# A change to a kernel

A Trainium2 kernel in Tile. Each change is traced through the code before it is run; then its result is given, and at the end why.

## The inputs

From the reference program:

~~~python
kernel_name = 'mk_sandwich_d1_jaxref_r4_da72ca'
_drawn_inputs = setup_inputs
def setup_inputs(seed: int=0):
    np.random.seed(seed)
    _w = jnp.asarray
    def _L0_attn_setup():
        import jax, jax.numpy as jnp
        import numpy as np
        DIM = 256
        DIM_HEAD = 64
        HEADS = DIM // DIM_HEAD
        B, N = (2, 512)
        LN_EPS = 1e-05
        RMS_EPS = 1e-08
        def _rmsnorm(x, gamma):
            d = x.shape[-1]
            norm = jnp.linalg.norm(x, axis=-1, keepdims=True) * d ** (-0.5)
            return x / jnp.maximum(norm, RMS_EPS) * gamma
        def _layernorm(x, gamma, beta):
            mu = jnp.mean(x, axis=-1, keepdims=True)
            var = jnp.var(x, axis=-1, keepdims=True)
            return (x - mu) * jax.lax.rsqrt(var + LN_EPS) * gamma + beta
        key = jax.random.key(seed)
        ks = jax.random.split(key, 8)
        s = DIM ** (-0.5)
        return {'x': jax.random.normal(ks[0], (B, N, DIM), dtype=jnp.float32), 'ln_gamma': jnp.ones((DIM,), jnp.float32), 'ln_beta': jnp.zeros((DIM,), jnp.float32), 'q_gamma': jnp.ones((DIM_HEAD,), jnp.float32), 'k_gamma': jnp.ones((DIM_HEAD,), jnp.float32), 'w_q': jax.random.normal(ks[1], (DIM, DIM), jnp.float32) * s, 'w_k': jax.random.normal(ks[2], (DIM, DIM), jnp.float32) * s, 'w_v': jax.random.normal(ks[3], (DIM, DIM), jnp.float32) * s, 'w_o': jax.random.normal(ks[4], (DIM, DIM), jnp.float32) * s, 'b_o': jnp.zeros((DIM,), jnp.float32)}
    _L0_attn_in = _L0_attn_setup()
    def _L0_ffn_setup():
        import jax, jax.numpy as jnp
        import numpy as np
        B, S, H, E = (2, 2048, 256, 8)
        SCALE = 0.5
        key = jax.random.key(seed)
        k1, k2 = jax.random.split(key)
        x = jax.random.normal(k1, (B, S, H), dtype=jnp.float32)
        gate_w = jax.random.normal(k2, (E, H), dtype=jnp.float32) * 0.02
        coeff = SCALE * (1.0 + 0.05 * jnp.arange(E, dtype=jnp.float32))
        expert_w = coeff[:, None, None] * jnp.eye(H, dtype=jnp.float32)
        return {'x': x, 'gate_w': gate_w, 'expert_w': expert_w}
    _L0_ffn_in = _L0_ffn_setup()
    _d = {'L0_attn_x': _L0_attn_in['x'], 'L0_attn_ln_gamma': _L0_attn_in['ln_gamma'], 'L0_attn_ln_beta': _L0_attn_in['ln_beta'], 'L0_attn_q_gamma': _L0_attn_in['q_gamma'], 'L0_attn_k_gamma': _L0_attn_in['k_gamma'], 'L0_attn_w_q': _L0_attn_in['w_q'], 'L0_attn_w_k': _L0_attn_in['w_k'], 'L0_attn_w_v': _L0_attn_in['w_v'], 'L0_attn_w_o': _L0_attn_in['w_o'], 'L0_attn_b_o': _L0_attn_in['b_o'], 'L0_ffn_gate_w': _L0_ffn_in['gate_w'], 'L0_ffn_expert_w': _L0_ffn_in['expert_w']}
    _x0 = _d['L0_attn_x']
    _d['L0_attn_x'] = jax.random.normal(jax.random.fold_in(jax.random.key(seed), 1), (2, 2048, 256), dtype=_x0.dtype)
    del _x0
    return _d
def setup_inputs(seed=0):
    import zlib
    import numpy as np
    out = dict(_drawn_inputs(seed))
    spreads = {'L0_attn_ln_gamma': (1.0, 0.2),
     'L0_attn_ln_beta': (0.0, 0.1),
     'L0_attn_q_gamma': (1.0, 0.2),
     'L0_attn_k_gamma': (1.0, 0.2),
     'L0_attn_b_o': (0.0, 0.1)}
    factors = {}
    for name, (base, spread) in spreads.items():
        noise = np.random.default_rng([zlib.crc32(name.encode()), seed]).standard_normal(out[name].shape)
        drawn = base * np.exp(spread * noise) if base else spread * noise
        out[name] = jnp.asarray(drawn.astype(out[name].dtype))
    for name, factor in factors.items():
        out[name] = (out[name] * factor).astype(out[name].dtype)
    return out
~~~

## The kernel

This version passes the check below. Parts that the changes do not touch are left out, as marked.

~~~python
from contextlib import ExitStack
from typing import NamedTuple
import concourse.bass as bass
import concourse.tile as tile
from concourse import mybir
from concourse.masks import make_identity, make_upper_triangular
from concourse._compat import with_exitstack
F32 = mybir.dt.float32
I32 = mybir.dt.int32
U32 = mybir.dt.uint32
AF = mybir.ActivationFunctionType
ALU = mybir.AluOpType
# ... lines 13 to 17 left out
def kernel_body(
    ctx: ExitStack,
    tc: tile.TileContext,
    x: bass.AP,
    ln_gamma: bass.AP,
    ln_beta: bass.AP,
    q_gamma: bass.AP,
    k_gamma: bass.AP,
    w_q: bass.AP,
    w_k: bass.AP,
    w_v: bass.AP,
    w_o: bass.AP,
    b_o: bass.AP,
    gate_w: bass.AP,
    expert_w: bass.AP,
    out: bass.AP,
):
    nc = tc.nc
    P = 128
    B, N, D = x.shape
    E = gate_w.shape[0]
    DH = q_gamma.shape[0]
    H = D // DH
    NCH = D // P
    NT = N // P
    NTT = B * NT
    KB = 512
    NKB = N // KB
    QT4 = KB // P
    XG = 4
    HP = P // DH
    const = ctx.enter_context(tc.tile_pool(name="const", bufs=1))
    store = ctx.enter_context(tc.tile_pool(name="store", bufs=1))
# ... lines 51 to 78 left out
    early = ctx.enter_context(ExitStack())
    raw = early.enter_context(tc.tile_pool(name="raw_w", bufs=2))
# ... lines 81 to 88 left out
    half = const.tile([P, 1], F32, tag="half", name="half")
    nc.gpsimd.memset(half, 0.5)
# ... lines 91 to 97 left out
    for r in range(HP):
# ... lines 99 to 113 left out
    nc.gpsimd.tensor_tensor(bound, gmx2, half, ALU.pow)
# ... lines 115 to 120 left out
    def turn_weight(w, pt, dst, copy=nc.vector.tensor_copy):
        for ic in range(NCH):
            for oc in range(NCH):
                nc.tensor.transpose(
                    pt[:, ic * NCH + oc, :], w[:, oc, ic * P : (ic + 1) * P], ident
                )
        copy(dst, pt.rearrange("p (i o) c -> p i (o c)", i=NCH))
    psum_w = early.enter_context(
        tc.tile_pool(name="psum_w", bufs=2, space=bass.MemoryType.PSUM)
    )
    idle = psum_w.tile([P, P], F32, tag="idle", name="idle", bufs=1)
    for _ in range(18):
        nc.tensor.transpose(idle, ident, ident)
    for i, (w, name) in enumerate(((wq_raw, "pt_wq"), (wk_raw, "pt_wk"))):
        pt = psum_w.tile([P, KB // P, P], F32, tag="ps_w", name=name)
        turn_weight(w, pt, wqkT[:, :, i, :], nc.scalar.copy)
    early.close()
    def turn_gate(pt):
        for ic in range(NCH):
            nc.tensor.transpose(
                pt[:, ic, :E], gate_raw[:, ic * P : (ic + 1) * P], ident[:E, :E]
            )
        nc.vector.tensor_copy(gateT, pt[:, :NCH, :E])
    def choose(small, pg, t, pick=None):
# ... lines 145 to 147 left out
        nc.vector.scalar_tensor_tensor(tied, pg, top, eidx, ALU.is_equal, ALU.mult)
        first = small.tile([P, 1], F32, tag="first", name=f"first{t}")
        nc.vector.tensor_reduce(first, tied, AX.X, ALU.min)
        if pick is None:
            pick = small.tile([P, E], F32, tag="pick", name=f"pick{t}")
# ... lines 153 to 159 stand in the diff
        wv_raw = load_raw(raw, w_v, "wv_raw", nc.sync)
        wo_raw = load_raw(raw, w_o, "wo_raw", nc.sync)
        small = path.enter_context(tc.tile_pool(name="small_b", bufs=8))
        kv = path.enter_context(tc.tile_pool(name="kv", bufs=2))
        path.enter_context(
            tc.manual_schedule(
                engines={
                    mybir.EngineType.PE,
                    mybir.EngineType.DVE,
# ... lines 169 to 173 left out
        wk = path.enter_context(tc.tile_pool(name="wk", bufs=2))
        route = path.enter_context(tc.tile_pool(name="route", bufs=1))
        dram = path.enter_context(
            tc.tile_pool(name="dram", bufs=1, space=bass.MemoryType.DRAM)
# ... lines 178 to 180 left out
        before = route.tile([P, P], F32, tag="before", name="before")
# ... lines 182 to 187 left out
        def turn_values():
            turn_weight(wv_raw, four(ps_m("pt_wv")), wvT)
            yield
        def turn_rest():
            nc.gpsimd.tensor_scalar(g_q8, g_q, DH**-0.5, None, ALU.mult)
            yield
            turn_weight(wo_raw, four(ps_m("pt_wo")), woT)
            turn_gate(four(ps_m("pt_gate")))
            yield
        def tables():
            make_upper_triangular(nc, before, 1.0, diag=False)
            nc.gpsimd.memset(allones, 1.0)
            for r, step, per_partition in ((col, 1, 0), (col128, P, 0), (token, P, 1)):
                nc.gpsimd.iota(
                    r,
                    [[step, r.shape[-1]]],
                    base=0,
                    channel_multiplier=per_partition,
# ... lines 206 to 215 stand in the diff
            wait: float = 0.2
            take: str = ""
# ... lines 218 to 223 stand in the diff
        def rsqrt(dst, src, scale, shift, op):
            n = src.shape[-1]
            t = small.tile([P, 2 * H], F32, tag="rs_t", name="rs_t")
            nc.vector.tensor_scalar(t[:, :n], src, scale, shift, ALU.mult, op)
            nc.gpsimd.tensor_tensor(dst, t[:, :n], mhalf[:, :n], ALU.pow)
# ... lines 229 to 235 left out
        def norm(src, name, shift=None):
# ... lines 237 to 239 left out
            if attending:
                rsqrt(rs, mv[:, 1:2], 1.0, LN_EPS, ALU.add)
                nc.gpsimd.tensor_scalar(shift, mv[:, 0:1], rs, -1.0, ALU.mult, ALU.mult)
            else:
# ... lines 244 to 246 left out
                yield then("DVE", 0.4)
# ... lines 248 to 250 left out
        def norm_on_act(dst, src, name):
# ... lines 252 to 255 left out
            sq = wk.tile([P, 2 * D], F32, tag="sq", name=f"sq_{name}", bufs=1)
            nc.scalar.activation(sq[:, :D], dst, AF.Square, bias=less, accum_out=square)
            nc.scalar.activation(sd, square, AF.Sqrt, bias=eps, scale=1.0 / D)
            yield then("DVE", 0.2, give="m")
# ... lines 260 to 265 left out
        class Batch:
            def __init__(self, b):
                self.b = b
                self.QT = [None] * NKB
                self.done = set()
                self.KT = kv.tile([P, NCH, N], F32, tag="KT", name=f"KT{b}")
                self.V = kv.tile([P, NT, D], F32, tag="V", name=f"V{b}")
        def project(bt, t):
            n = f"{bt.b}_{t}"
# ... lines 275 to 285 stand in the diff
                )
            xnT = wk.tile([P, NCH, P], F32, tag="xnT", name=f"xnT_{n}")
            for c in range(NCH):
                nc.scalar.activation(
                    xnT[:, c, :],
                    pt[:, c * P : (c + 1) * P],
# ... lines 292 to 296 left out
            pqk = ps_m(f"pqk{n}")
# ... lines 298 to 305 left out
            pv = ps_m(f"pv{n}")
# ... lines 307 to 312 left out
                    stop=(c == NCH - 1),
                )
            qk = wk.tile([P, 2 * D], F32, tag="qk", name=f"qk_{n}", bufs=4)
            nc.scalar.copy(qk, pqk)
# ... lines 317 to 330 stand in the diff
            )
            yield
            pt = ps_m(f"pt_qk{n}")
            for c in range(2 * NCH):
                nc.tensor.transpose(
                    pt[:, c * P : (c + 1) * P], qk[:, c * P : (c + 1) * P], ident
                )
            cols = bass.ts(t, P)
            qb, j = divmod(t, QT4)
            if bt.QT[qb] is None:
                bt.QT[qb] = kv.tile([P, NCH, KB], F32, tag="QT", name=f"QT{n}", bufs=NKB + 1)
            pt3 = pt.rearrange("p (c n) -> p c n", n=P)
            qt = bt.QT[qb][:, :, bass.ts(j, P)]
# ... lines 344 to 350 left out
            bt.done.add(t)
            yield
        def expert_weights(e):
# ... lines 354 to 357 left out
            turn_weight(w, four(ps_m(f"pt_we{e}")), wt)
            for c in range(NCH):
                own = wt[:, c, c * P : (c + 1) * P]
                nc.vector.tensor_tensor(own, own, ident, ALU.add)
# ... lines 362 to 367 left out
        def more_room():
            for i in range(2):
                acc = wk.tile([P, HP, KB], F32, tag="acc", name=f"rows{i}", bufs=2)
                rows.extend(acc[:, r, i : i + D] for r in range(HP) for i in range(0, KB, D))
            p = wk.tile([P, HP, KB], F32, tag="p", name="spare", bufs=5)
            spare.extend(p[:, r, i : i + D] for r in range(HP) for i in range(0, KB, D))
# ... lines 374 to 380 left out
        def load_experts():
# ... lines 382 to 384 left out
            xg = wk.tile([P, 6, D], F32, tag="rows", name="rows", bufs=1)
            rows.extend(xg[:, i, :] for i in range(6))
            weD = kv.tile([P, NCH, E, D], F32, tag="KT", name="weD")
# ... lines 388 to 403 left out
        def order(gr):
            T, S, n = gr.T, gr.S, gr.name
            ps = ps_m(f"rank{n}")
# ... lines 407 to 411 left out
            def te(name):
                return wk.tile([P, NT, E], F32, tag="te", name=f"{name}{n}", bufs=3)[:, :T, :]
# ... lines 414 to 416 left out
            while k < T:
                more = te(f"upto{k}_")
                nc.vector.tensor_copy(more[:, :k, :], upto[:, :k, :])
                nc.vector.tensor_tensor(
                    more[:, k:, :], upto[:, k:, :], upto[:, : T - k, :], ALU.add
# ... lines 422 to 424 left out
            over = wk.tile([P, E, NT], F32, tag="over", name=f"over{n}", bufs=1)[:, :, :T]
# ... lines 426 to 431 left out
            tiles = small.tile([P, E], F32, tag="tiles", name=f"tiles{n}")
            nc.vector.tensor_reduce(tiles, over, AX.X, ALU.add)
            end = tiles
            k = 1
            while k < E:
                more = small.tile([P, E], F32, tag="tiles", name=f"end{k}_{n}")
                nc.vector.tensor_copy(more[:, :k], end[:, :k])
                nc.vector.tensor_tensor(more[:, k:], end[:, k:], end[:, : E - k], ALU.add)
# ... lines 440 to 445 left out
            nc.vector.tensor_tensor(w, w, rank, ALU.add)
            nc.vector.scalar_tensor_tensor(
                w, start.unsqueeze(1).to_broadcast([P, T, E]), float(P), w, ALU.mult, ALU.add
# ... lines 449 to 451 left out
            nc.vector.tensor_reduce(pos, w, AX.X, ALU.add)
            nc.vector.tensor_copy(gr.pos, pos)
            yield
            sl = wk.tile([P, NT + E, E - 1], F32, tag="over", name=f"sl{n}", bufs=1)[:, :S, :]
# ... lines 456 to 462 left out
            nc.vector.tensor_reduce(exp, sl, AX.X, ALU.add)
            nc.vector.tensor_copy(gr.exp, exp)
            ge = wk.tile([P, NT, NT + E], F32, tag="ge", name=f"ge{n}", bufs=1)[:, :T, : S + 1]
# ... lines 466 to 472 left out
            nc.vector.tensor_reduce(tile_1, ge, AX.X, ALU.add)
            row = small.tile([P, NT], F32, tag="row", name=f"row{n}", bufs=1)[:, :T]
            nc.vector.tensor_scalar(row, tile_1, -float(P), float(P), ALU.mult, ALU.add)
            nc.vector.tensor_tensor(row, row, pos, ALU.add)
            ids = wk.tile([P, NT, NT + E], F32, tag="ids", name=f"ids{n}", bufs=1)[:, :T, :S]
# ... lines 478 to 482 left out
            for t in range(0, T, QT4):
                eq = wk.tile([P, 2 * D], F32, tag="qk", name=f"inrow{n}_{t}", bufs=4)
                inrow.append(eq.rearrange("p (t d) -> p t d", d=P))
                nc.vector.tensor_tensor(
                    inrow[-1],
                    row[:, t : t + QT4].unsqueeze(2).to_broadcast([P, QT4, P]),
                    col.unsqueeze(1).to_broadcast([P, QT4, P]),
# ... lines 490 to 496 stand in the diff
                    ps[:, :S],
                    inrow[t // QT4][:, t % QT4, :],
                    ids[:, t, :],
                    start=(t == 0),
                    stop=(t == T - 1),
                )
# ... lines 503 to 515 stand in the diff
            n = f"{gr.name}{j}"
            assert ring and rows, "a tile of places with no room"
            w, xg = ring.pop(0), rows.pop(0)
            nc.gpsimd.indirect_dma_start(
                out=xg,
                out_offset=None,
                in_=gr.x2n[:, :],
                in_offset=bass.IndirectOffsetOnAxis(ap=gr.src[:, j : j + 1], axis=0),
# ... lines 524 to 528 left out
                engines=[mybir.EngineType.SP],
                min_val=0,
                max_val=E - 1,
            )
            nc.sync.dma_start(
# ... lines 534 to 540 stand in the diff
                nc.tensor.transpose(
                    pt[:, c * P : (c + 1) * P], xg[:, c * P : (c + 1) * P], ident
                )
            yield then("ACT", 0.4)
            xT = wk.tile([P, NCH, P], F32, tag="xT", name=f"xT{n}", bufs=4)
            nc.scalar.copy(xT, pt[:, :D].rearrange("p (c n) -> p c n", n=P))
            rows.append(xg)
            yield later("PE", 0.9, take="mf", give="m")
            pe = ps_m(f"pe{n}")[:, :D]
# ... lines 550 to 553 left out
            ring.append(w)
            f = spare.pop() if spare else None
            own = f is None
            if own:
                f = wk.tile([P, D], F32, tag="fl", name=f"f{n}", bufs=5)
            yield then("ACT", 1.5 if j % 3 == 0 else 0.4, give="x")
            if attending or j % 3:
                nc.scalar.copy(f, pe)
                yield then("DVE", 0.7, give="m")
# ... lines 563 to 565 left out
            yield later("ACT", 0.6)
# ... lines 567 to 570 left out
            yield later("", 0.0, 2.5)
            if not own:
                spare.append(f)
            yield later("", 0.0, give="f")
        free = []
# ... lines 576 to 582 stand in the diff
                    free.extend(qt[:, c, :] for c in range(NCH))
                z = free.pop(0)
            o, x2 = z[:, :D], z[:, D:]
            nc.gpsimd.indirect_dma_start(
                out=o,
                out_offset=None,
                in_=gr.fn[:, :],
                in_offset=bass.IndirectOffsetOnAxis(ap=gr.pos[:, t : t + 1], axis=0),
                bounds_check=gr.S * P - 1,
                oob_is_err=False,
# ... lines 593 to 599 stand in the diff
            )
            tt = gr.first + t
            nc.sync.dma_start(out=out_f[tt * P : (tt + 1) * P, :], in_=o)
            yield later("", 0.0)
        def project_out(tt, j, parts, y, dst=None):
            pys = ps_s(f"py{tt}")
            ends = [(c, r, *p) for c, p in parts for r in range(HP)]
            for c, r, oT, rt in ends:
                rows = slice(r * DH, (r + 1) * DH)
                nc.tensor.matmul(
                    pys[:, r, c * D : (c + 1) * D],
                    oT[rows, bass.ts(j, P)],
                    woT[rows, c, :],
                    start=True,
                    stop=True,
                )
            yield then("DVE", 0.5 * len(ends) + 0.7)
            for c, r, oT, rt in ends:
                z = dst
                if dst is None or (c, r) != ends[-1][:2]:
                    z = wk.tile([P, D], F32, tag="y", name=f"y{tt}_{c}_{r}", bufs=3)
                nc.vector.scalar_tensor_tensor(
                    z,
                    pys[:, r, c * D : (c + 1) * D],
                    rt[:, r * QT4 + j : r * QT4 + j + 1],
                    y,
                    ALU.mult,
                    ALU.add,
                )
# ... lines 629 to 631 left out
        def first_chunk(tt, j, oT, rt):
            y = wk.tile([P, D], F32, tag="y0", name=f"y0_{tt}", bufs=QT4)
            firsts_of[tt] = yield from project_out(tt, j, [(0, (oT, rt))], bo, y)
            yield later("", 0.0, give="s")
        def tokens(bt, qb, j, oTs, rts, gr):
            tt = bt.b * NT + qb * QT4 + j
            parts = list(enumerate(zip(oTs, rts)))[1 if tt in firsts_of else 0 :]
            if gr:
                y, xr = None, wk.tile([P, D], F32, tag="xr", name=f"xr{tt}")
            else:
                kept = wk.tile([P, HP, KB], F32, tag="p", name=f"kept{tt}", bufs=5)
                x2n, last = kept[:, 0, :D], kept[:, 0, D:]
                y, xr = kept[:, 1, D:], last
            y = yield from project_out(tt, j, parts, firsts_of.get(tt, bo), y)
            nc.sync.dma_start(out=xr, in_=x_f[tt * P : (tt + 1) * P, :])
            if gr:
                away = gr.away[:, tt - gr.first : tt - gr.first + 1]
            else:
                away = small.tile([P, 1], F32, tag="away", name=f"away{tt}")
            scale, _ = yield from norm(y, f"z{tt}", away)
            yield later("DVE", 1.2, give="s")
# ... lines 653 to 659 stand in the diff
            if gr:
                rows = slice((tt - gr.first) * P, (tt - gr.first + 1) * P)
                nc.sync.dma_start(out=gr.x2[rows, :], in_=x2)
                nc.sync.dma_start(out=gr.x2n[rows, :], in_=x2n)
            yield later("PE", 0.3, take="m")
            pt = ps_m(f"pt_f{tt}")
            for c in range(NCH):
                nc.tensor.transpose(
                    pt[:, c * P : (c + 1) * P], x2n[:, c * P : (c + 1) * P], ident
                )
            yield then("ACT", 0.4)
            if gr:
                xT = wk.tile([P, NCH, P], F32, tag="xT", name=f"xT{tt}", bufs=4)
            else:
                xT = kept[:, 1, :D].rearrange("p (c n) -> p c n", n=P)
            nc.scalar.copy(xT, pt[:, :D].rearrange("p (c n) -> p c n", n=P))
            yield later("PE", 0.4, take="m", give="m")
            pg = ps_m(f"pg{tt}")
# ... lines 678 to 685 left out
            yield then("DVE", 0.8)
            pick = choose(small, pg[:, :E], tt, gr and gr.picks[:, tt - gr.first, :])
            yield later("PE", 3.8, take="" if gr else "s", give="m", order=2)
            if gr:
                gr.met += 1
                if gr.met == gr.T:
                    queue.append((now, order(gr)))
                    queue.sort(key=lambda q: q[0])
                return
            f = None
            EB = KB // D
            for e in range(E):
                if e % (HP * EB) == 0:
                    if e:
                        yield then("PE", 3.8, -1.8, take="s", give="s", order=2)
                    pes = ps_s(f"pe{tt}_{e}").rearrange("p r (e d) -> p r e d", d=D)
                    for r in range(HP):
# ... lines 703 to 712 left out
                    yield then("DVE", 2.0 if e == 0 else 2.7)
                z = last
                if (e + 1) % (HP * EB):
                    z = wk.tile([P, D], F32, tag="f", name=f"f{tt}_{e}")
                pe = pes[:, e // EB % HP, e % EB, :]
                if f is None:
                    nc.vector.tensor_scalar(z, pe, pick[:, e : e + 1], None, ALU.mult)
                else:
                    nc.vector.scalar_tensor_tensor(
                        z, pe, pick[:, e : e + 1], f, ALU.mult, ALU.add
                    )
                f = z
            scale, shift = yield from norm(f, f"f{tt}")
            yield later("ACT", 0.6, give="s")
            nc.scalar.activation(f, f, AF.Identity, bias=shift, scale=scale)
            yield later("DVE", 0.5)
            nc.vector.scalar_tensor_tensor(f, f, away, x2, ALU.add, ALU.add)
            nc.sync.dma_start(out=out_f[tt * P : (tt + 1) * P, :], in_=f)
            yield later("", 0.0)
        queue, running = [], []
        def early(g):
            firsts.add(g)
            return g
        firsts, begun = set(), {}
        have = dict(m=3, s=2, x=4, f=4)
        def settle(g, step):
            if step is None or step is running:
                nexts.pop(g, None)
                return
            nexts[g] = step
            for k in step.give:
                have[k] += 1
        nexts = {}
        def advance(g):
            while True:
                step = nexts.get(g) or opening.pop(g, None)
                for k in step.take if step else ():
                    have[k] -= 1
                step = next(g, running)
# ... lines 752 to 758 stand in the diff
                if new[-1] in firsts:
                    advance(new[-1])
            old = running[:]
            running.extend(new)
            due = old + [g for g in new if g not in firsts]
# ... lines 764 to 769 stand in the diff
        def finish():
            nonlocal clock
            ready, clear = {}, {}
            while queue or running:
                best = None
                for rank, g in enumerate(running + [g for _, g in queue]):
                    step = nexts.get(g) or opening.get(g) or Next("", 0.0)
                    if any(have[k] < step.take.count(k) for k in step.take):
# ... lines 778 to 781 left out
                    at = max(ready.get(g, 0.0), since, clear.get(step.engine, 0.0))
                    order = order_of.get(g, 0) if step.order < 0 else step.order
                    key = (at, order, rank)
                    if best is None or key < best[0]:
                        best = key, g, step
                (at, *_), g, step = best
                if g not in running:
                    queue[:] = [q for q in queue if q[1] is not g]
                    running.append(g)
                gates.pop(g, None)
                opening.pop(g, None)
                clock = end = at + step.cost
                clear[step.engine] = end if step.engine else 0.0
                for k in step.take:
                    have[k] -= 1
                step = next(g, running)
                settle(g, step)
                if step is running:
                    running.remove(g)
                else:
                    ready[g] = end + (step.wait if step else 0.0)
        opening, gates, order_of = {}, {}, {}
        clock = 0.0
        def opens(g, step, order, gate=None):
            opening[g], order_of[g] = step, order
            if gate:
                gates[g] = gate
            return g
        batches = [Batch(b) for b in range(B)]
        for t in range(NT):
            queue.append((t, project(batches[0], t)))
        steps = [
            (b, qb, c, kc)
            for b in range(B)
# ... lines 816 to 820 left out
        for name, first, n in (("A", 0, NT), ("B", NT, NT - QT4)):
            groups.append(Group(name, n))
            groups[-1].first = first
        queue.append((NT + NT * NKB + 4, load_experts()))
# ... lines 825 to 831 stand in the diff
        def projected(t):
            return NT + 4 + 3 * t
        for t in range(NT):
# ... lines 835 to 841 stand in the diff
        def ready(i):
            b, qb, c, kc = steps[i]
            return batches[b].done.issuperset({kc, *range(qb * QT4, (qb + 1) * QT4)})
        def scores(i):
            b, qb, c, kc = steps[i]
            bt = batches[b]
            s = ps_s(f"s{i}")
            for r in range(HP):
                rows = slice(r * DH, (r + 1) * DH)
                nc.tensor.matmul(
                    s[:, r, :],
                    bt.KT[rows, c, bass.ts(kc, P)],
                    bt.QT[qb][rows, c, :],
                    start=True,
                    stop=True,
                )
            p = wk.tile([P, HP, KB], F32, tag="p", name=f"p{i}", bufs=5)
# ... lines 859 to 865 stand in the diff
                        sm[:, r * QT4 + j : r * QT4 + j + 1],
                        acc[:, r, bass.ts(j, P)],
                        ones,
                        start=True,
                        stop=True,
                    )
            yield then("DVE", 0.3)
            nc.vector.reciprocal(rt, sm[:, : HP * QT4])
            summed[0], summed[1] = i, clock + 0.2
            yield later("", 0.0)
        def add(i, p):
            nonlocal acc, first
            kc = steps[i][3]
            if kc == 0:
                first = p
            elif kc == 1:
                acc = wk.tile([P, HP, KB], F32, tag="acc", name=f"acc{i}", bufs=2)
                nc.vector.tensor_tensor(acc, first, p, ALU.add)
            else:
                nc.vector.tensor_tensor(acc, acc, p, ALU.add)
        def weigh(i, p):
            nonlocal po
            b, qb, c, kc = steps[i]
            if kc == 0:
                po = psum.tile([P, KB], F32, tag="ps_o", name=f"po{i}", bufs=1)
            for r in range(HP):
                h = c * HP + r
# ... lines 893 to 897 left out
                    stop=(kc == NT - 1),
                )
        summed = [None, 0.0]
        po = acc = first = None
# ... lines 902 to 932 stand in the diff
                    for j in range(QT4):
                        tt = b * NT + qb * QT4 + j
                        w = opens(first_chunk(tt, j, oT, rt), Next("PE", 0.5, take="s"), 0)
                        queue.append((now + 2 + j, w))
                if c == NCH - 1:
# ... lines 938 to 951 stand in the diff
        psum = path.enter_context(
            tc.tile_pool(name="psum_g", bufs=1, space=bass.MemoryType.PSUM)
        )
        raw = path.enter_context(tc.tile_pool(name="raw_g", bufs=2))
        small = path.enter_context(tc.tile_pool(name="small_g", bufs=4))
        gst = path.enter_context(tc.tile_pool(name="gst", bufs=1))
# ... lines 958 to 961 left out
        def ps_s(name):
            return psum.tile([P, KB], F32, tag="ps_s", name=name, bufs=5)
        def ps_t(name):
            return psum.tile([P, KB // P, P], F32, tag="ps_t", name=name, bufs=2)
        def ps_o(name):
            return psum.tile([P, DH], F32, tag="ps_o", name=name, bufs=1)
# ... lines 968 to 984 left out
        with ExitStack() as attn_ctx:
            kv = attn_ctx.enter_context(tc.tile_pool(name="kv", bufs=1))
            wk = attn_ctx.enter_context(tc.tile_pool(name="wk", bufs=2))
            def project(b):
                QT = kv.tile([P, NCH, N], F32, tag="QT", name=f"QT{b}")
                KT = kv.tile([P, NCH, N], F32, tag="KT", name=f"KT{b}")
                V = kv.tile([P, NT, D], F32, tag="V", name=f"V{b}")
                xns, qkns = {}, {}
                def norms(t):
                    n = f"{b}_{t}"
                    x1 = wk.tile([P, D], F32, tag="x1", name=f"x1_{n}")
                    layernorm(x1, x_tile(b * NT + t), f"a{n}")
                    xn = wk.tile([P, D], F32, tag="xn", name=f"xn_{n}")
                    layernorm(xn, x1, f"b{n}")
                    xns[t] = xn
                def products(t):
                    n = f"{b}_{t}"
                    xn = xns.pop(t)
                    pt = ps_t(f"pt_x{n}")
                    for c in range(NCH):
                        nc.tensor.transpose(pt[:, c, :], xn[:, c * P : (c + 1) * P], ident)
                    xnT = wk.tile([P, NCH, P], F32, tag="xnT", name=f"xnT_{n}")
                    for c in range(NCH):
                        nc.scalar.activation(
                            xnT[:, c, :],
                            pt[:, c, :],
# ... lines 1011 to 1014 left out
                    pqk = ps_s(f"pqk{n}")
# ... lines 1016 to 1023 left out
                    pv = ps_s(f"pv{n}")
# ... lines 1025 to 1033 left out
                    sq = wk.tile([P, 2 * D], F32, tag="sq", name=f"sq_{n}", bufs=1)
                    nc.scalar.activation(sq, pqk, AF.Square)
                    ss = small.tile([P, 2 * H], F32, tag="ss", name=f"ss_{n}")
                    nc.vector.tensor_reduce(
                        ss, sq.rearrange("p (g d) -> p g d", d=DH), AX.X, ALU.add
# ... lines 1039 to 1047 left out
                    qkn = wk.tile([P, 2 * D], F32, tag="qkn", name=f"qkn_{n}")
# ... lines 1049 to 1055 left out
                def turns(t):
                    n = f"{b}_{t}"
                    qkn = qkns.pop(t)
                    pt = ps_t(f"pt_qk{n}")
                    for c in range(2 * NCH):
                        nc.tensor.transpose(pt[:, c, :], qkn[:, c * P : (c + 1) * P], ident)
                    cols = bass.ts(t, P)
                    nc.vector.tensor_scalar(
                        QT[:, :, cols], pt[:, :NCH, :], g_q, DH**-0.5, ALU.mult, ALU.mult
                    )
                    nc.scalar.activation(
                        KT[:, :, cols], pt[:, NCH : 2 * NCH, :], AF.Copy, scale=g_k
                    )
                for t in range(NT + 2):
# ... lines 1070 to 1075 left out
                    if b == 0:
                        if t < E:
                            ew_raw[t] = load_raw(raw, expert_w[t], f"g_we_raw{t}")
                        if 0 < t <= E:
                            turn_weight(
                                ew_raw.pop(t - 1), ps_t(f"pt_we{t - 1}"), weT[:, :, t - 1, :]
                            )
                return QT, KT, V
            def attend(b, QT, KT, V):
                osbs = {}
                def scores(qt, h):
                    n = f"{b}_{qt}_{h}"
                    hp, r0 = divmod(h * DH, P)
                    rows = slice(r0, r0 + DH)
                    banks = []
                    mx4 = small.tile([P, NKB], F32, tag="mx4", name=f"mx4_{n}")
                    for c in range(NKB):
                        s = ps_s(f"s{n}_{c}")
                        nc.tensor.matmul(
                            s,
                            QT[rows, hp, bass.ts(qt, P)],
                            KT[rows, hp, bass.ts(c, KB)],
                            start=True,
                            stop=True,
                        )
                        nc.vector.tensor_reduce(mx4[:, c : c + 1], s, AX.X, ALU.max)
                        banks.append(s)
                    nmx = small.tile([P, 1], F32, tag="nmx", name=f"nmx_{n}")
                    nc.vector.tensor_reduce(nmx, mx4, AX.X, ALU.max, negate=True)
                    p = wk.tile([P, N], F32, tag="p", name=f"p_{n}")
                    sum4 = small.tile([P, NKB], F32, tag="sum4", name=f"sum4_{n}")
                    for c in range(NKB):
                        nc.scalar.activation(
                            p[:, bass.ts(c, KB)],
                            banks[c],
                            AF.Exp,
                            bias=nmx,
                            accum_out=sum4[:, c : c + 1],
                        )
                    return p, sum4
                def values(qt, h, p, sum4):
                    n = f"{b}_{qt}_{h}"
                    G = KB // P
                    pT = wk.tile([P, NT, P], F32, tag="pT", name=f"pT_{n}", bufs=1)
# ... lines 1120 to 1130 left out
                    for g in range(NKB):
                        pt = ps_t(f"pt_p{n}_{g}")
                        for j in range(G):
                            nc.tensor.transpose(pt[:, j, :], p[:, bass.ts(g * G + j, P)], ident)
                        if g % 2 == 0:
                            nc.vector.tensor_copy(pT[:, g * G : (g + 1) * G, :], pt)
                        else:
                            nc.scalar.copy(pT[:, g * G : (g + 1) * G, :], pt)
# ... lines 1139 to 1142 left out
                    nc.vector.tensor_reduce(tot, sum4, AX.X, ALU.add)
                    rt = small.tile([P, 1], F32, tag="rt", name=f"rt_{n}")
                    nc.vector.reciprocal(rt, tot)
                    if h == 0:
                        osbs[qt] = wk.tile([P, D], F32, tag="osb", name=f"osb_{b}_{qt}")
                    nc.vector.tensor_scalar(
                        osbs[qt][:, h * DH : (h + 1) * DH], po, rt, None, ALU.mult
                    )
                def project_out(qt):
                    n = f"{b}_{qt}"
                    osb = osbs.pop(qt)
                    pt = ps_t(f"pt_o{n}")
                    for c in range(NCH):
                        nc.tensor.transpose(pt[:, c, :], osb[:, c * P : (c + 1) * P], ident)
                    oT = wk.tile([P, NCH, P], F32, tag="oT", name=f"oT_{n}")
                    nc.scalar.copy(oT, pt[:, :NCH, :])
                    py = ps_s(f"py{n}")
                    for c in range(NCH):
                        nc.tensor.matmul(
                            py[:, :D],
                            oT[:, c, :],
# ... lines 1164 to 1167 left out
                    nc.vector.tensor_tensor(ys[b * NT + qt], py[:, :D], bo, ALU.add)
                units = [(qt, h) for qt in range(NT) for h in range(H)]
                held = scores(*units[0])
                for i, (qt, h) in enumerate(units):
                    ahead = scores(*units[i + 1]) if i + 1 < len(units) else None
                    values(qt, h, *held)
                    held = ahead
# ... lines 1175 to 1177 left out
            for b in range(B):
                attend(b, *project(b))
        ffn = path.enter_context(tc.tile_pool(name="ffn", bufs=3))
        x2s, x2ns, banks, picks, fs = {}, {}, {}, {}, {}
# ... lines 1182 to 1189 left out
        def experts(t):
            pt = ps_t(f"pt_f{t}")
# ... lines 1192 to 1266 left out
def kernel(**inputs):
# ... lines 1268 to 1274 left out
    for name in _INS:
        a = _np.ascontiguousarray(inputs[name])
        arrays[f"in_{name}_dram"] = a
        args.append(nc.dram_tensor(f"in_{name}_dram", a.shape, _mybir.dt.from_np(a.dtype), kind="ExternalInput").ap())
    for i, (shape, dtype) in enumerate(_OUTS):
        dt = _mybir.dt.from_np(_np.dtype(dtype))
        args.append(nc.dram_tensor(f"out_{i}_dram", shape, dt, kind="ExternalOutput").ap())
# ... lines 1282 to 1286 left out
~~~

## The check

Each version is built for the chip and then run in the instruction-level simulator with its race detector on. The run must end, and the outputs must be finite and agree with the reference within bounds. A version can fail by a data race, a semaphore race, a deadlock, NaN or inf, wrong values, a read of memory that it has not written, or a refusal by the build. The simulator fills memory that was never written with NaN and refuses most reads of bytes that still belong to an earlier tile. Tile gives a tile its slot at its first write; tiles of one tag take their slots in the order in which the code first writes them, while other ready work may be reordered; a deadlock over slots is found when the kernel is built.

## Change 1, to the kernel above

~~~diff
--- before.py
+++ after.py
@@ -153,7 +153,8 @@
         nc.vector.tensor_scalar(pick, eidx, first, None, ALU.is_equal)
         return pick
     def bounded_path():
-        psum = path.enter_context(
+        banks = ExitStack()
+        psum = banks.enter_context(
             tc.tile_pool(name="psum_b", bufs=1, space=bass.MemoryType.PSUM)
         )
         raw = path.enter_context(tc.tile_pool(name="raw_b", bufs=2))
@@ -206,10 +207,22 @@
                     allow_small_or_imprecise_dtypes=True,
                 )
             yield
+        other = []
         def ps_m(name):
-            return psum.tile([P, KB], F32, tag="ps_m", name=name, bufs=3)
+            if not attending:
+                return psum.tile([P, KB], F32, tag="ps_m", name=name, bufs=3)
+            if not other:
+                pair = ps_s(name)
+                other.append(pair[:, 1])
+                return pair[:, 0]
+            return other.pop()
+        def ps_1(name):
+            if not attending:
+                return ps_m(name)
+            return psum.tile([P, KB], F32, tag="ps_1", name=name, bufs=1)
         def ps_s(name):
-            return psum.tile([P, HP, KB], F32, tag="ps_s", name=name, bufs=2)
+            bufs = 3 if attending else 2
+            return psum.tile([P, HP, KB], F32, tag="ps_s", name=name, bufs=bufs)
         class Next(NamedTuple):
             engine: str
             cost: float
@@ -218,6 +231,7 @@
             give: str = ""
             later: bool = False
             order: int = -1
+            behind: bool = False
         then = Next
         def later(*args, **kw):
             return Next(*args, later=True, **kw)
@@ -275,11 +289,11 @@
             src = x_tile(bt.b * NT + t)
             mv, rs = moments(src, f"a{n}")
             rsqrt(rs, mv[:, 1:2], 1.0 + LN_EPS, LN_EPS * LN_EPS, ALU.add)
-            yield
+            yield later("DVE", 0.4)
             xn = wk.tile([P, D], F32, tag="xn", name=f"xn_{n}")
             nc.vector.tensor_scalar(xn, src, mv[:, 0:1], rs, ALU.subtract, ALU.mult)
             yield
-            pt = ps_m(f"pt_x{n}")
+            pt = ps_1(f"pt_x{n}")
             for c in range(NCH):
                 nc.tensor.transpose(
                     pt[:, c * P : (c + 1) * P], xn[:, c * P : (c + 1) * P], ident
@@ -317,14 +331,14 @@
             nc.scalar.copy(bt.V[:, t, :], pv[:, :D])
             sq = wk.tile([P, 2 * D], F32, tag="sq", name=f"sq_{n}", bufs=1)
             nc.scalar.activation(sq, qk, AF.Square)
-            yield
+            yield later("DVE", 0.9)
             ss = small.tile([P, 2 * H], F32, tag="ss", name=f"ss_{n}")
             nc.vector.tensor_reduce(
                 ss, sq.rearrange("p (g d) -> p g d", d=DH), AX.X, ALU.add
             )
             rn = small.tile([P, 2 * H], F32, tag="rn", name=f"rn_{n}")
             rsqrt(rn, ss, 1.0 / DH, RMS_EPS * RMS_EPS, ALU.max)
-            yield
+            yield later("DVE", 0.7)
             qk3 = qk.rearrange("p (g d) -> p g d", d=DH)
             nc.vector.tensor_tensor(
                 qk3, qk3, rn.unsqueeze(2).to_broadcast([P, 2 * H, DH]), ALU.mult
@@ -490,7 +504,8 @@
                     ALU.is_equal,
                 )
             yield
-            yield
+            if not wide:
+                yield
             ps = ps_m(f"src{n}")
             for t in range(T):
                 nc.tensor.matmul(
@@ -503,13 +518,13 @@
             nc.vector.tensor_copy(gr.src, ps[:, :S])
             at = now + 1
             for j in range(S):
-                at += 0.34 if at >= len(steps) // PAIR + lead else 1
+                at += 0.34 if at >= len(steps) // 2 + lead else 1
                 g = opens(early(places(gr, j)), Next("POOL", 1.3), 0, lambda: 0.0 if ring and rows else None)
                 queue.append((at, g))
             for t in range(T):
-                at += 0.5 if at >= len(steps) // PAIR + lead else 1
+                at += 0.5 if at >= len(steps) // 2 + lead else 1
                 g = opens(early(collect(gr, t)), Next("POOL", 1.3), 3, lambda: None if gr.left else gr.written)
-                queue.append((at + 4, g))
+                queue.append((at + (8 if wide else 4), g))
             queue.sort(key=lambda q: q[0])
             yield
         def places(gr, j):
@@ -534,7 +549,7 @@
                 out=w, in_=weTd[bass.ds(e, 1)].rearrange("e p c d -> p (e c) d")
             )
             yield later("PE", 0.3, 3.0, take="mx")
-            if attending:
+            if attending and not wide:
                 yield later("PE", 0.3, take="mx", give="mx")
             pt = ps_m(f"pt_g{n}")
             for c in range(NCH):
@@ -576,7 +591,7 @@
         def collect(gr, t):
             n = f"{gr.name}{t}"
             if attending:
-                z = wk.tile([P, 2 * D], F32, tag="fg", name=f"fg{n}")
+                z = wk.tile([P, 2 * D], F32, tag="fg", name=f"fg{n}", bufs=4)
             else:
                 if not free:
                     qt = kv.tile([P, NCH, KB], F32, tag="QT", name=f"fg{n}", bufs=NKB + 1)
@@ -593,7 +608,7 @@
             )
             nc.sync.dma_start(out=x2, in_=gr.x2[t * P : (t + 1) * P, :])
             yield later("DVE", 0.5, 3.0)
-            if attending:
+            if attending and not wide:
                 yield later("DVE", 0.5)
             nc.vector.scalar_tensor_tensor(
                 o, x2, gr.away[:, t : t + 1], o, ALU.add, ALU.add
@@ -653,7 +668,7 @@
             x2 = wk.tile([P, D], F32, tag="x2", name=f"x2_{tt}", bufs=4)
             nc.vector.scalar_tensor_tensor(x2, y, scale, xr, ALU.mult, ALU.add)
             scale, shift = yield from norm(x2, f"y{tt}")
-            yield later("ACT", 0.6)
+            yield later("ACT", 0.6, behind=True)
             if gr:
                 x2n = wk.tile([P, D], F32, tag="x2n", name=f"x2n{tt}")
             nc.scalar.activation(x2n, x2, AF.Identity, bias=shift, scale=scale)
@@ -752,7 +767,18 @@
                 settle(g, step)
                 if step is None or step is running or step.later:
                     return step is not running
+        def turn(g):
+            if g in nexts:
+                return 0 if nexts[g].engine == "DVE" else 2
+            if g in opening:
+                return 1 if "s" in opening[g].take else 3 if g in sums else 2
+            return 2
+        sums = set()
+        def behind():
+            for g in [g for g in running if g in nexts and nexts[g].behind]:
+                advance(g)
         def between(now):
+            other.clear()
             new = []
             while queue and queue[0][0] <= now:
                 new.append(queue.pop(0)[1])
@@ -764,6 +790,8 @@
             begun.update((g, now) for g in new)
             if now < NT + 4:
                 due.sort(key=lambda g: max(2 - now + begun[g], -1) % 4)
+            else:
+                due.sort(key=turn)
             for g in due:
                 if not advance(g):
                     running.remove(g)
@@ -825,7 +853,11 @@
         queue.append((2, turn_values()))
         queue.append((3, turn_rest()))
         queue.append((NT + 4, tables()))
-        PAIR = 2
+        AHEAD = NT
+        parts = [range(i, i + 2) for i in range(0, AHEAD, 2)]
+        parts += [range(i, i + 4) for i in range(AHEAD, len(steps), 4)]
+        half = len(steps) // B
+        twice = {*range(half, half + 24), *range(len(steps) - NCH * NT, len(steps))}
         def fetch(g):
             load_x(g, None)
             yield
@@ -835,7 +867,7 @@
             queue.append((projected(t), project(batches[1], t)))
         for g in range(2, NTT // XG):
             last = (g - 1) * XG - 1
-            queue.append((last + 1 if last < NT else projected(last - NT) + 1, fetch(g)))
+            queue.append((last + 1 if last < NT else projected(last - NT) + 4, fetch(g)))
         for e in range(E):
             queue.append((NT + 2 * e, expert_weights(e)))
         queue.sort(key=lambda q: q[0])
@@ -859,7 +891,7 @@
             nc.scalar.activation(p, s, AF.Exp, bias=nbound)
             return p
         def block_sums(i, acc, rt):
-            sm = ps_m(f"sm{i}")
+            sm = ps_1(f"sm{i}")
             for r in range(HP):
                 for j in range(QT4):
                     nc.tensor.matmul(
@@ -902,31 +934,30 @@
         oTs, rts = [], []
         attending = True
         now = lead = 0
-        while not all(ready(i) for i in range(PAIR)):
-            between(now)
-            now += 1
-        held = [scores(i) for i in range(PAIR)]
-        for g in range(len(steps) // PAIR):
-            mine = range(g * PAIR, (g + 1) * PAIR)
-            following = [i + PAIR for i in mine if i + PAIR < len(steps)]
-            while not all(ready(i) for i in following):
+        wide = False
+        for g, mine in enumerate(parts):
+            while not all(ready(i) for i in mine):
                 between(now)
                 now += 1
-            lead = now - g
-            ahead = [scores(i) for i in following]
+            lead = now - mine[0] // 2
+            wide = len(mine) == 4 and mine[0] not in twice
+            held = [scores(i) for i in mine]
+            between(now)
+            now += 2 if wide else 1
             for i, p in zip(mine, held):
                 add(i, p)
-            between(now)
-            now += 1
             for i, p in zip(mine, held):
                 weigh(i, p)
-            held = ahead
+            if wide:
+                behind()
             b, qb, c, kc = steps[mine[-1]]
             if kc == NT - 1:
-                oT = wk.tile([P, KB], F32, tag="oT", name=f"oT{g}", bufs=4)
+                oT = wk.tile([P, KB], F32, tag="oT", name=f"oT{g}", bufs=2)
                 nc.scalar.copy(oT, po)
                 rt = small.tile([P, HP * QT4], F32, tag="rt", name=f"rt{g}")
-                queue.append((now, opens(block_sums(g, acc, rt), Next("PE", 1.0), 0)))
+                w = opens(block_sums(g, acc, rt), Next("PE", 1.0), 0)
+                sums.add(w)
+                queue.append((now, w))
                 oTs.append(oT)
                 rts.append(rt)
                 if b == B - 1 and qb == NKB - 1 and c < NCH - 1:
@@ -938,14 +969,22 @@
                     tt = b * NT + qb * QT4
                     gr = next((g for g in groups if g.first <= tt < g.first + g.T), None)
                     last = gr and tt + QT4 == gr.first + gr.T
-                    gap = 1 if last else 4 if following else 1
+                    gap = 1 if last or g + 1 == len(parts) else 4
                     for j in range(QT4):
                         w = tokens(batches[b], qb, j, oTs, rts, gr)
-                        opens(w, Next("PE", 0.5, take="s"), 0, lambda: summed[1] if summed[0] == len(steps) // PAIR - 1 else None)
+                        opens(w, Next("PE", 0.5, take="s"), 0, lambda: summed[1] if summed[0] == len(parts) - 1 else None)
                         queue.append((now + 1 + gap * j, w))
                     oTs, rts = [], []
                 queue.sort(key=lambda q: q[0])
+            if len(mine) == 4 and not wide:
+                between(now)
+                now += 1
         attending = False
+        banks.close()
+        banks = path.enter_context(ExitStack())
+        psum = banks.enter_context(
+            tc.tile_pool(name="psum_t", bufs=1, space=bass.MemoryType.PSUM)
+        )
         more_room()
         finish()
     def general_path():
~~~

### Trace

1. Hunks in order.
 - `psum_b` moves onto its own stack, `banks`.
 - `ps_m`, while `attending`, hands out the two halves of a `ps_s` pair through the list `other`. `ps_1` is new with one buffer, and `ps_s` goes from 2 to 3 buffers.
 - `Next` gains `behind`. `project` gets `later("DVE", ...)` yields, and `pt_x` moves to `ps_1`.
 - `order` and `places` drop a yield when `wide`. `collect` delays differ and its tag `fg` goes to `bufs=4`.
 - `tokens` marks its ACT step `behind=True`.
 - `between` clears `other` and sorts by `turn`. `PAIR` becomes `parts`, in groups of 2 and then 4.
 - `block_sums` uses `ps_1`.
 - The main loop scores a part, calls `between`, adds and weighs. The tag `oT` goes from 4 buffers to 2.
 - After the loop `psum_b` closes and `psum_t` opens.

2. PSUM banks. While attending, `ps_s` takes 3 × 2 = 6, `ps_1` takes 1 and `ps_o` takes 1, which is 8. The Trainium skill's PSUM page gives 8 banks of 2 KiB, and one `[P, KB]` fp32 tile is 2 KiB. After the switch, `ps_m` takes 3 and `ps_s` 2 × 2, which is 7. Both sums fit.

3. SBUF. `fg` grows by two tiles of 2 × 256 × 4 = 2048 bytes. `oT` shrinks by two tiles of 512 × 4 = 2048 bytes. The net change is 0 if both tags held their old counts (`wk` has `bufs=2`).

4. Shared pairs: can the second half of a pair be claimed after three further `ps_s` tiles, so that a later PE write needs the slot first? Within one `between`, `turn` puts openings with `"s"` (1) before the `ps_m` users (2). The DVE resumptions (0) printed take no PSUM. `other.clear()` at the next `between` drops a stale half, so it is never used after the scores. `behind()` resumes at the `x2n` activation, issues it and, if `gr`, the stores of `x2` and `x2n`, and stops at `yield later("PE", 0.3, take="m")`, before any `ps_m`. No fault appears in the printed lines. The left-out lines of `order` decide whether its `rank` bank is read across a yield.

5. Is a PSUM tile alive when `banks.close()` runs? In `tokens`, `places` and `project_out`, the PSUM read follows a `then` yield, and `advance` runs on until a step with `later`. The reads printed there therefore precede the pause. Left-out lines aside, this closes.

6. Tag `p`, five buffers. A wide part writes four `p` tiles, and `add` and `weigh` read all four before the next part. `first` is set at kc 0 and read at kc 1, in the same part because parts start on even steps. This closes.

7. Tag `oT`. The writer is `nc.scalar.copy(oT, po)`, once per (b, qb, c) block of `NT = 16` steps. The readers are the matmuls in `project_out`, `oT[rows, bass.ts(j, P)]`, which take the tile directly. For each qb the two tiles (c = 0 and 1) go to four `tokens` generators. They are queued by `queue.append((now + 1 + gap * j, w))` with `gap = 4`, unless the group or the parts end there. Question: have all four run before a third `oT` is written, now that only two slots exist?

8. By hand, b = 0, with 2048 / 512 = 4 query blocks and NCH = 2. The comprehension's last lines are left out. The order b, qb, c, kc is forced by the printed uses: `po` restarts at kc 0, and `oTs` is reset after `c == NCH - 1`.
 - Steps 0–15 (c = 0) go in pairs, and their end writes oT #1 in slot 0.
 - Steps 16–31 (c = 1) go as four wide parts. Their end writes oT #2 in slot 1.
 - Call `now` at that point T. `last` is false, since 0 + 4 is not 16, so `gap` is 4. The four generators are queued at T+1, T+5, T+9 and T+13.

9. Steps 32–47 (qb 1, c = 0) are four wide parts, as they are outside `twice` (128–151 and 224–255). Each runs `between(now)` once and then `now += 2`.
 - All 16 projections of batch 0 were already required by steps 0–15, so `while not all(ready(i) for i in mine)` adds no rounds.
 - The rounds are `between(T)`, `between(T+2)`, `between(T+4)` and `between(T+6)`.
 - `queue[0][0] <= now` admits T+1 in the second and T+5 in the fourth. T+9 and T+13 are still queued.
 - The fourth part then reaches `kc == NT - 1` and writes oT #3.

10. oT #3 needs a slot at its first write. Slots 0 and 1 hold oT #1 and #2, which the generators for j = 2 and j = 3 still have to read, so neither tile can be released yet. With four buffers, slots 2 and 3 were free here.

11. Could the ACT copy simply wait while PE goes on to those readers? The copy is the last reader of the current `po`, and `po` has `bufs=1`. The next part (steps 48–51, qb 1, c = 1) runs `between(T+8)`, which does not admit T+9. Then `weigh` at kc = 0 makes a new `po`, whose first PE matmul needs the bank released by the oT #3 copy.
 - The `tokens` matmul for j = 2 is issued on PE only after that, in a later `between`. PE is named in `manual_schedule`, so its code order stands.
 - The cycle is: oT #3 copy waits for the j = 2 matmul, that matmul stands on PE behind the new `po` matmul, and the new `po` matmul waits for the oT #3 copy. It holds even if ACT can reorder.

12. Could an earlier start break the cycle? The generators enter only through `queue` at those times, and `firsts` holds only `early(...)` ones, which these are not. The cycle stays.

13. Other places. `rt` is in `small_b` with 8 buffers, so its lifetime is not the limit. `fg` with four buffers only gains room. The take and give counts of `places` balance without the extra `mx` step, because the dropped step took and gave the same letters.

14. Ranking. The `oT` slot cycle arises at the third `oT` tile for any data, early in the first batch, and depends on no timing. The unseen lines of `order` are only a possible, later matter. The forecast is a deadlock over the two `oT` slots, closed through the single `ps_o` bank and found when the kernel is built.

Verdict before the run: it deadlocks (chance of passing: 4 in 100).

### Result

The version deadlocked.

~~~text
DeadlockException: Deadlock detected!
Tile weD_3698 (needed by I-3699, InstDMACopy from kernel.py::403) is waiting for a slot of tag 'KT' of pool 'kv' (bufs=2); all of that tag's slots are held by KT0_212, KT1_214.
Tile oT15_1651 (needed by I-1652, InstTensorCopy from kernel.py::956) is waiting for a slot of tag 'oT' of pool 'wk' (bufs=2); all of that tag's slots are held by oT11_1321, oT7_1085.
Tile s51_1669 (needed by I-1670, InstMatmult from kernel.py::883) is waiting for a slot of tag 'ps_s' of pool 'psum_b' (bufs=3); all of that tag's slots are held by s48_1654, s49_1659, s50_1664.
Tile xr4_2147 (needed by I-2161, InstDMACopy from kernel.py::661) is waiting for a slot of tag 'xr' of pool 'wk' (bufs=2); all of that tag's slots are held by xr2_1782, xr3_1941.
If the tiles on a line above must be live at the same time, raise bufs= for their tag or give some of them another tag.
  line 1321, in kernel: with _tile.TileContext(nc) as tc:
~~~

## Trying a fix

Steps 9 to 11 found it: `oT15` is the third tile, and `oT7` and `oT11` hold both slots. The message shows PE stopping already at `s51`, before the new `po`. One more slot suffices: the j = 3 reader enters at T+14, before `oT19` is written.

~~~diff
--- before.py
+++ after.py
@@ -953,5 +953,5 @@
             b, qb, c, kc = steps[mine[-1]]
             if kc == NT - 1:
-                oT = wk.tile([P, KB], F32, tag="oT", name=f"oT{g}", bufs=2)
+                oT = wk.tile([P, KB], F32, tag="oT", name=f"oT{g}", bufs=3)
                 nc.scalar.copy(oT, po)
                 rt = small.tile([P, HP * QT4], F32, tag="rt", name=f"rt{g}")
~~~

`oT15` takes the third slot. `oT19` reuses that of `oT7` after the round at T+14 has issued the last reader, and later blocks repeat this. The `xr4` and `weD` lines likely only follow from the stall. The cost is 2048 bytes per partition over the earlier total, with free SBUF unknown. A hidden fault over the shared PSUM pairs, in the left-out lines of `order`, is the other risk. Chance of passing: 66 in 100.

The patched version was refused by the build.

~~~text
ValueError: Not enough space for pool "route" with 3.1875 kb per partition, max_allocated=0 in MemoryType.SB. There was 2.1875 kb per partition left
  Pool allocated at kernel.py:176
  line 1322, in kernel: kernel_body(tc, *args)
~~~

### A second try, on top of the first

The first try fell short on space: the build stopped at pool `route`, so its answer to the slot cycle is untested. The third `oT` tile costs 512 × 4 = 2048 bytes per partition; `route` needs 3.1875 KiB and finds 2.1875, so 1 KiB is missing. Trace step 3 shows that change 1 itself adds nothing. Tag `fl` holds five tiles of 256 × 4 = 1024 bytes, so one fewer frees exactly 1 KiB. Its owners, `places`, take a step marked `f` from `have`, which starts at 4. While attending, `wide` likely admits two per round, and an older tile's Identity step and store come before newer tiles are written, so four cover two rounds. Cutting `fg` instead would undo room that the change added, and `oT` must stay at three.

~~~diff
--- before.py
+++ after.py
@@ -571,5 +571,5 @@
             own = f is None
             if own:
-                f = wk.tile([P, D], F32, tag="fl", name=f"f{n}", bufs=5)
+                f = wk.tile([P, D], F32, tag="fl", name=f"f{n}", bufs=4)
             yield then("ACT", 1.5 if j % 3 == 0 else 0.4, give="x")
             if attending or j % 3:
~~~

`route` gets its 3.1875 KiB with nothing to spare, and `oT19` can follow the readers of `oT7`. A fifth `fl` tile would wait on a store issued earlier in code order, which closes no cycle by the printed lines. What remains is an SBUF pool made after `route`, another use of `fl` in left-out lines, or a fault over the shared PSUM pairs that the `oT` cycle hid. Chance of passing: 66 in 100.

The patched version passed the check.

The run confirms that three `oT` slots and four `fl` slots together pass the check; the patched version was not run on a chip. The patch cures the fault for the check and keeps the change's other lines. It gives up one of the four `oT` slots from before the change and one `fl` buffer. That the Identity step and store precede newer `fl` writes rests on left-out lines.

## Why change 1 failed

The deciding rule is Tile's: a tile gets its slot at its first write, and a slot is free only after every reader of its earlier tile is done. Here the later readers are issued on PE behind work that the waiting write holds up, so waiting cannot free the slot. Before the change, four slots left room for the third tile. The second fault, which the first try brought in, was space: a slot given back has to fit in what the pools leave of SBUF.

On a chip. The build stops while the instructions are being ordered, so no program exists and nothing reaches a chip.

The trace in hindsight. The real cause was reached in steps 7 to 10, with step 10 deciding: the third `oT` tile needs a slot while j = 2 and j = 3 still have to read the first two.

Step 11 closes the loop through the single `po` bank. That wait stands in the code, but the message shows PE stopping earlier, at `s51`, on a `ps_s` slot. The doubt in step 4 about the left-out `rank` lines is not what failed; the patched version leaves those lines alone and passes. Step 3 holds: the added `fg` tiles balance the removed `oT` tiles, so the `oT` tile that the first try gave back came on top of that balance.

To carry over. When a change cuts the buffers of a tag, find where the last reader of each tile is issued, and count the later tiles of that tag that are written before it in code order. A write that finds no free slot only waits, unless the reader it waits for stands behind work that this write holds up; then it is a deadlock.
